# A change to a kernel

A Trainium2 kernel in Tile. Each change is traced through the code before it is run; then its result is given, and at the end why.

## The reference

~~~python
import numpy as np
import jax
import jax.numpy as jnp
def _softmax(x, axis=-1):
    return jax.nn.softmax(x, axis=axis)
def _gelu(x):
    return jax.nn.gelu(x, approximate=True)
def _silu(x):
    return jax.nn.silu(x)
def _sigmoid(x):
    return jax.nn.sigmoid(x)
def _layernorm(x, axis=-1, eps=1e-05):
    m = jnp.mean(x, axis=axis, keepdims=True)
    v = jnp.var(x, axis=axis, keepdims=True)
    return (x - m) / jnp.sqrt(v + eps)
def _scatter_add(tgt, idx, src, axis=0):
    return tgt.at[idx].add(src)
def _segment_sum(src, seg, n):
    return jax.ops.segment_sum(src, seg, n)
kernel_name = 'mk_seq_postln_d1_jaxref_r8_c759ae'
def setup_inputs(seed: int=0):
    np.random.seed(seed)
    _w = jnp.asarray
    def _L0_attn_setup():
        import jax, jax.numpy as jnp
        import numpy as np
        D_MODEL = 128
        N_HEADS = 16
        WINDOW = 32
        SEQ = 512
        BATCH = 1
        NEG_INF = -1e+30
        key = jax.random.key(seed)
        ks = jax.random.split(key, 5)
        scale = 0.02
        inp = {'x': jax.random.normal(ks[0], (BATCH, SEQ, D_MODEL), jnp.float32)}
        for i, name in enumerate(['Wq', 'Wk', 'Wv', 'Wo']):
            inp[name] = jax.random.normal(ks[1 + i], (D_MODEL, D_MODEL), jnp.float32) * scale
        for name in ['bq', 'bk', 'bv', 'bo']:
            inp[name] = jnp.zeros((D_MODEL,), jnp.float32)
        return inp
    _L0_attn_in = _L0_attn_setup()
    def _L0_ffn_setup():
        import jax, jax.numpy as jnp
        import numpy as np
        B, S, D, E, F, TOP_K = (4, 256, 128, 8, 512, 2)
        key = jax.random.key(seed)
        k0, k1, k2, k3 = jax.random.split(key, 4)
        init = lambda k, shape, fan: (jax.random.normal(k, shape, jnp.float32) / np.sqrt(fan)).astype(jnp.float32)
        return {'x': jax.random.normal(k0, (B, S, D), jnp.float32), 'gate_w': init(k1, (D, E), D), 'w1': init(k2, (E, D, F), D), 'b1': jnp.zeros((E, F), jnp.float32), 'w2': init(k3, (E, F, D), F), 'b2': jnp.zeros((E, D), jnp.float32)}
    _L0_ffn_in = _L0_ffn_setup()
    _d = {'L0_attn_x': _L0_attn_in['x'], 'L0_attn_Wq': _L0_attn_in['Wq'], 'L0_attn_bq': _L0_attn_in['bq'], 'L0_attn_Wk': _L0_attn_in['Wk'], 'L0_attn_bk': _L0_attn_in['bk'], 'L0_attn_Wv': _L0_attn_in['Wv'], 'L0_attn_bv': _L0_attn_in['bv'], 'L0_attn_Wo': _L0_attn_in['Wo'], 'L0_attn_bo': _L0_attn_in['bo'], 'L0_ffn_gate_w': _L0_ffn_in['gate_w'], 'L0_ffn_w1': _L0_ffn_in['w1'], 'L0_ffn_b1': _L0_ffn_in['b1'], 'L0_ffn_w2': _L0_ffn_in['w2'], 'L0_ffn_b2': _L0_ffn_in['b2']}
    _x0 = _d['L0_attn_x']
    _d['L0_attn_x'] = jax.random.normal(jax.random.fold_in(jax.random.key(seed), 1), (32, 256, 128), dtype=_x0.dtype)
    del _x0
    return _d
def reference(L0_attn_x, L0_attn_Wq, L0_attn_bq, L0_attn_Wk, L0_attn_bk, L0_attn_Wv, L0_attn_bv, L0_attn_Wo, L0_attn_bo, L0_ffn_gate_w, L0_ffn_w1, L0_ffn_b1, L0_ffn_w2, L0_ffn_b2):
    def _L0_attn_ref(x, Wq, bq, Wk, bk, Wv, bv, Wo, bo):
        import jax, jax.numpy as jnp
        import numpy as np
        D_MODEL = 128
        N_HEADS = 16
        WINDOW = 32
        SEQ = 512
        BATCH = 1
        NEG_INF = -1e+30
        B, S, D = x.shape
        H = N_HEADS
        hd = D // H
        q = (x @ Wq + bq).reshape(B, S, H, hd).transpose(0, 2, 1, 3)
        k = (x @ Wk + bk).reshape(B, S, H, hd).transpose(0, 2, 1, 3)
        v = (x @ Wv + bv).reshape(B, S, H, hd).transpose(0, 2, 1, 3)
        scale = 1.0 / jnp.sqrt(jnp.asarray(hd, x.dtype))
        scores = jnp.einsum('bhqd,bhkd->bhqk', q, k) * scale
        i = jnp.arange(S)[:, None]
        j = jnp.arange(S)[None, :]
        allowed = (j <= i) & (i - j < WINDOW)
        scores = jnp.where(allowed, scores, NEG_INF)
        attn = jax.nn.softmax(scores, axis=-1)
        out = jnp.einsum('bhqk,bhkd->bhqd', attn, v)
        out = out.transpose(0, 2, 1, 3).reshape(B, S, D)
        return out @ Wo + bo
    def _L0_ffn_ref(x, gate_w, w1, b1, w2, b2):
        import jax, jax.numpy as jnp
        import numpy as np
        B, S, D, E, F, TOP_K = (4, 256, 128, 8, 512, 2)
        b, s, d = x.shape
        e = gate_w.shape[1]
        xf = x.reshape(-1, d)
        t = xf.shape[0]
        logits = xf @ gate_w
        top_w, top_idx = jax.lax.top_k(logits, TOP_K)
        top_w = jax.nn.softmax(top_w.astype(jnp.float32), axis=-1).astype(x.dtype)
        combine = jnp.zeros((t, e), x.dtype).at[jnp.arange(t)[:, None], top_idx].add(top_w)
        h = jax.nn.gelu(jnp.einsum('td,edf->tef', xf, w1) + b1, approximate=False)
        y = jnp.einsum('tef,efd->ted', h, w2) + b2
        out = jnp.einsum('ted,te->td', y, combine)
        return out.reshape(b, s, d)
    x = L0_attn_x
    x = _layernorm(x + _L0_attn_ref(x, L0_attn_Wq, L0_attn_bq, L0_attn_Wk, L0_attn_bk, L0_attn_Wv, L0_attn_bv, L0_attn_Wo, L0_attn_bo), axis=-1)
    x = _layernorm(x + _L0_ffn_ref(x, L0_ffn_gate_w, L0_ffn_w1, L0_ffn_b1, L0_ffn_w2, L0_ffn_b2), axis=-1)
    return x
_drawn_inputs = setup_inputs
def setup_inputs(seed=0):
    import zlib
    import numpy as np
    out = dict(_drawn_inputs(seed))
    spreads = {'L0_attn_bq': (0.0, 0.8),
     'L0_attn_bk': (0.0, 0.8),
     'L0_attn_bv': (0.0, 0.1),
     'L0_attn_bo': (0.0, 0.1),
     'L0_ffn_b1': (0.0, 0.1),
     'L0_ffn_b2': (0.0, 0.1)}
    factors = {'L0_attn_Wq': 7.801, 'L0_attn_Wk': 7.443}
    for name, (base, spread) in spreads.items():
        noise = np.random.default_rng([zlib.crc32(name.encode()), seed]).standard_normal(out[name].shape)
        drawn = base * np.exp(spread * noise) if base else spread * noise
        out[name] = jnp.asarray(drawn.astype(out[name].dtype))
    for name, factor in factors.items():
        out[name] = (out[name] * factor).astype(out[name].dtype)
    return out
~~~

## The kernel

This version passes the check below.

~~~python
import math
from contextlib import ExitStack
import concourse.bass as bass
import concourse.tile as tile
from concourse import mybir
from concourse.bass import ts
from concourse.masks import make_identity
from concourse._compat import with_exitstack
F32 = mybir.dt.float32
AF = mybir.ActivationFunctionType
ALU = mybir.AluOpType
AX = mybir.AxisListType
PSUM = bass.MemoryType.PSUM
P = 128
TB = 512
NT = TB // P
W = 32
NEG = -1.0e30
EPS = 1e-5
def bcast(ap, axis, n):
    ap = ap.unsqueeze(axis)
    shape = list(ap.shape)
    shape[axis] = n
    return ap.to_broadcast(shape)
@with_exitstack
def attention_moe_kernel(
    ctx: ExitStack,
    tc: tile.TileContext,
    x: bass.AP,
    Wq: bass.AP,
    bq: bass.AP,
    Wk: bass.AP,
    bk: bass.AP,
    Wv: bass.AP,
    bv: bass.AP,
    Wo: bass.AP,
    bo: bass.AP,
    gate_w: bass.AP,
    w1: bass.AP,
    b1: bass.AP,
    w2: bass.AP,
    b2: bass.AP,
    out: bass.AP,
):
    nc = tc.nc
    B, S, D = x.shape
    E, _, F = w1.shape
    H = 16
    HD = D // H
    HG = P // W
    NG = H // HG
    NB = S // W
    SB = TB // S
    NBLK = B * S // TB
    FC = F // P
    SCALE = 1.0 / math.sqrt(HD)
    xf = x.rearrange("b s d -> (b s) d").rearrange("(n j p) d -> n p j d", j=NT, p=P)
    of = out.rearrange("b s d -> (b s) d").rearrange("(n j p) d -> n p j d", j=NT, p=P)
    const = ctx.enter_context(tc.tile_pool(name="const", bufs=1))
    io = ctx.enter_context(tc.tile_pool(name="io", bufs=3))
    p2 = ctx.enter_context(tc.tile_pool(name="p2", bufs=2))
    small = ctx.enter_context(tc.tile_pool(name="small", bufs=3))
    ps_m = ctx.enter_context(tc.tile_pool(name="ps_m", bufs=1, space=PSUM))
    ps_s = ctx.enter_context(tc.tile_pool(name="ps_s", bufs=1, space=PSUM))
    ps_h = ctx.enter_context(tc.tile_pool(name="ps_h", bufs=2, space=PSUM))
    ps_y = ctx.enter_context(tc.tile_pool(name="ps_y", bufs=1, space=PSUM))
    def load_x(i):
        xt = io.tile([P, NT, D], F32, tag="x", name=f"x_{i}")
        nc.sync.dma_start(xt, xf[i])
        return xt
    x_next = load_x(0)
    wq_sb = const.tile([P, D], F32, name="wq_sb")
    wk_sb = const.tile([P, D], F32, name="wk_sb")
    wv_sb = const.tile([P, D], F32, name="wv_sb")
    wo_sb = const.tile([P, D], F32, name="wo_sb")
    for t, src in ((wq_sb, Wq), (wk_sb, Wk), (wv_sb, Wv), (wo_sb, Wo)):
        nc.sync.dma_start(t, src)
    NR = E * FC + 3
    rows = const.tile([NR, P], F32, name="rows")
    nc.scalar.dma_start(rows[0 : E * FC, :], b1.rearrange("e (c f) -> (e c) f", f=P))
    for n, src in enumerate((bq, bk, bv)):
        r = E * FC + n
        nc.scalar.dma_start(rows[r : r + 1, :], src.unsqueeze(0))
    bo_bc = const.tile([P, D], F32, name="bo_bc")
    nc.scalar.dma_start(bo_bc, bo.partition_broadcast(P))
    gate_sb = const.tile([P, E], F32, name="gate_sb")
    nc.scalar.dma_start(gate_sb, gate_w)
    b2_sb = const.tile([E, D], F32, name="b2_sb")
    nc.scalar.dma_start(b2_sb, b2)
    w1_sb = const.tile([P, E, F], F32, name="w1_sb")
    w2_sb = const.tile([P, E, FC, D], F32, name="w2_sb")
    for e in range(E):
        nc.sync.dma_start(w1_sb[:, e, :], w1[e])
        nc.sync.dma_start(w2_sb[:, e, :, :], w2[e].rearrange("(c p) d -> p c d", p=P))
    ident = const.tile([P, P], F32, name="ident")
    make_identity(nc, ident)
    eps_t = const.tile([P, 1], F32, name="eps_t")
    nc.gpsimd.memset(eps_t, EPS)
    amask = const.tile([P, NB, 2 * W], F32, name="amask")
    nc.gpsimd.memset(amask, 0.0)
    for j in range(HG):
        m = amask[j * W : (j + 1) * W]
        nc.gpsimd.affine_select(
            out=m, in_=m, compare_op=ALU.is_gt, fill=NEG, base=0,
            pattern=[[0, NB], [1, 2 * W]], channel_multiplier=-1,
        )
        nc.gpsimd.affine_select(
            out=m, in_=m, compare_op=ALU.is_ge, fill=NEG, base=W,
            pattern=[[0, NB], [-1, 2 * W]], channel_multiplier=1,
        )
    nc.gpsimd.memset(amask[:, 0, 0:W], NEG)
    vmask = const.tile([P, NG, HG, HD], F32, name="vmask")
    nc.gpsimd.memset(vmask, 1.0)
    nc.gpsimd.affine_select(
        out=vmask, in_=vmask, compare_op=ALU.is_ge, fill=0.0, base=0,
        pattern=[[0, NG], [-W, HG], [0, HD]], channel_multiplier=1,
    )
    nc.gpsimd.affine_select(
        out=vmask, in_=vmask, compare_op=ALU.is_ge, fill=0.0, base=W - 1,
        pattern=[[0, NG], [W, HG], [0, HD]], channel_multiplier=-1,
    )
    qm4 = const.tile([P, NG, HG], F32, name="qm4")
    nc.gpsimd.memset(qm4, 1.0)
    nc.gpsimd.affine_select(
        out=qm4, in_=qm4, compare_op=ALU.is_ge, fill=0.0, base=0,
        pattern=[[-W, NG], [-HD, HG]], channel_multiplier=1,
    )
    nc.gpsimd.affine_select(
        out=qm4, in_=qm4, compare_op=ALU.is_ge, fill=0.0, base=HD - 1,
        pattern=[[W, NG], [HD, HG]], channel_multiplier=-1,
    )
    qmask = const.tile([P, HG], F32, name="qmask")
    nc.vector.tensor_reduce(qmask, qm4.rearrange("p g h -> p h g"), AX.X, ALU.add)
    rev = const.tile([P, E], F32, name="rev")
    nc.gpsimd.iota(rev, pattern=[[-1, E]], base=E, channel_multiplier=0,
                   allow_small_or_imprecise_dtypes=True)
    bias_ps = ps_m.tile([P, 512], F32, tag="m", name="bias_ps")
    nc.tensor.transpose(bias_ps[:, :NR], rows, ident[:NR, :NR])
    biases = const.tile([P, NR], F32, name="biases")
    nc.vector.tensor_copy(biases, bias_ps[:, :NR])
    bq_c, bk_c, bv_c = (biases[:, E * FC + n : E * FC + n + 1] for n in range(3))
    bqm = const.tile([P, HG], F32, name="bqm")
    nc.vector.tensor_scalar(bqm, qmask, bq_c, None, ALU.mult)
    def transpose_tiles(src, name):
        ps = ps_m.tile([P, TB], F32, tag="m", name=name)
        for j in range(NT):
            nc.tensor.transpose(ps[:, ts(j, P)], src[:, j, :], ident)
        return ps
    def layernorm(dst, src, name):
        st = small.tile([P, NT, 6], F32, tag="bn", name=f"bn_{name}")
        mv = small.tile([P, NT, 2], F32, tag="mv", name=f"mv_{name}")
        for j in range(NT):
            nc.vector.bn_stats(st[:, j, :], src[:, j, :])
            nc.vector.bn_aggr(mv[:, j, :], st[:, j, :])
        std = small.tile([P, NT], F32, tag="std", name=f"std_{name}")
        nc.scalar.activation(std, mv[:, :, 1], AF.Sqrt, bias=eps_t)
        rstd = small.tile([P, NT], F32, tag="rstd", name=f"rstd_{name}")
        nc.vector.reciprocal(rstd, std)
        for j in range(NT):
            nc.vector.tensor_scalar(
                dst[:, j, :], src[:, j, :], mv[:, j, 0:1], rstd[:, j : j + 1],
                ALU.subtract, ALU.mult,
            )
    def softmax(s, q_bd, kT, b, i):
        ps = ps_s.tile([P, NG, NB, 2 * W], F32, tag="s", name=f"s_ps_{i}_{b}")
        for n in range(NB):
            t0 = b * S + n * W
            for g in range(NG):
                rows_g = slice(g * W, (g + 1) * W)
                if n == 0:
                    keys = bcast(kT[rows_g, t0 : t0 + W], 1, 2)
                else:
                    keys = kT[rows_g, t0 - W : t0 + W]
                nc.tensor.matmul(
                    ps[:, g, n, :], q_bd[rows_g, b * NB + n, :, :], keys, start=True, stop=True
                )
        for g in range(NG):
            nc.vector.tensor_tensor(s[:, g], ps[:, g], amask, ALU.add)
        s3 = s.rearrange("p g n k -> p (g n) k")
        mx = small.tile([P, NG * NB], F32, tag="mx", name=f"mx_{i}_{b}")
        nc.vector.tensor_reduce(mx, s3, AX.X, ALU.max)
        nc.vector.tensor_tensor(s3, s3, bcast(mx, 2, 2 * W), ALU.subtract)
        nc.scalar.activation(s3, s3, AF.Exp, scale=SCALE)
        sm = small.tile([P, NG * NB], F32, tag="sm", name=f"sm_{i}_{b}")
        nc.vector.tensor_reduce(sm, s3, AX.X, ALU.add)
        rs = small.tile([P, NG * NB], F32, tag="rs", name=f"rs_{i}_{b}")
        nc.vector.reciprocal(rs, sm)
        nc.vector.tensor_tensor(s3, s3, bcast(rs, 2, 2 * W), ALU.mult)
    def attention(i, xt):
        x_ps = transpose_tiles(xt, f"x_ps_{i}")
        x4 = p2.tile([P, TB // W, HG, W], F32, tag="x4", name=f"x4_{i}")
        nc.scalar.copy(x4, bcast(x_ps.rearrange("p (n q) -> p n q", q=W), 2, HG))
        xT = x4[:, :, 0, :]
        q_ps = ps_m.tile([P, TB], F32, tag="m", name=f"q_ps_{i}")
        nc.tensor.matmul(q_ps, wq_sb, xT, start=True, stop=True)
        q_bd = p2.tile([P, TB // W, HG, W], F32, tag="q_bd", name=f"q_bd_{i}")
        for h in range(HG):
            nc.scalar.activation(
                q_bd[:, :, h, :], q_ps.rearrange("p (n q) -> p n q", q=W), AF.Identity,
                bias=bqm[:, h : h + 1], scale=qmask[:, h : h + 1],
            )
        k_ps = ps_m.tile([P, TB], F32, tag="m", name=f"k_ps_{i}")
        nc.tensor.matmul(k_ps, wk_sb, xT, start=True, stop=True)
        kT = p2.tile([P, TB], F32, tag="kT", name=f"kT_{i}")
        nc.scalar.activation(kT, k_ps, AF.Identity, bias=bk_c)
        v_bd = p2.tile([P, TB // W, D], F32, tag="v_bd", name=f"v_bd_{i}")
        for n4 in range(TB // W // 4):
            v_ps = ps_m.tile([P, 4, D], F32, tag="m", name=f"v_ps_{i}_{n4}")
            for n in range(4):
                xb = x4[:, 4 * n4 + n].rearrange("p h q -> p (h q)")
                nc.tensor.matmul(v_ps[:, n, :], xb, wv_sb, start=True, stop=True)
            nc.vector.tensor_tensor(
                v_bd[:, 4 * n4 : 4 * n4 + 4, :], v_ps,
                bcast(vmask.rearrange("p g h d -> p (g h d)"), 1, 4), ALU.mult,
            )
        aT = p2.tile([P, TB], F32, tag="aT", name=f"aT_{i}")
        for b in range(SB):
            s = p2.tile([P, NG, NB, 2 * W], F32, tag="s", name=f"s_{i}_{b}")
            softmax(s, q_bd, kT, b, i)
            pT = p2.tile([P, NG, NB * 2 * W], F32, tag="pT", name=f"pT_{i}_{b}")
            nc.vector.transpose(
                pT.rearrange("p g k -> p (g k)"), s.rearrange("p g n k -> p (g n k)")
            )
            a_ps = ps_m.tile([P, S], F32, tag="m", name=f"a_ps_{i}_{b}")
            for n in range(NB):
                for g in range(NG):
                    cols = min(2 * W, S - n * W)
                    nc.tensor.matmul(
                        a_ps[g * W : (g + 1) * W, n * W : n * W + cols],
                        v_bd[:, b * NB + n, g * W : (g + 1) * W],
                        pT[:, g, (2 * n + 1) * W : (2 * n + 1) * W + cols],
                        start=(n == 0), stop=(n == NB - 1), skip_group_check=True,
                    )
            nc.scalar.activation(aT[:, ts(b, S)], a_ps, AF.Identity, bias=bv_c)
        xb = p2.tile([P, NT, D], F32, tag="xb", name=f"xb_{i}")
        nc.gpsimd.tensor_tensor(xb, xt, bcast(bo_bc, 1, NT), ALU.add)
        o_ps = ps_m.tile([P, NT, D], F32, tag="m", name=f"o_ps_{i}")
        for j in range(NT):
            nc.tensor.matmul(o_ps[:, j, :], aT[:, ts(j, P)], wo_sb, start=True, stop=True)
        nc.vector.tensor_tensor(xb, o_ps, xb, ALU.add)
        x1 = p2.tile([P, NT, D], F32, tag="x1", name=f"x1_{i}")
        layernorm(x1, xb, f"a{i}")
        return x1
    def route(i, x1, x1T):
        def st(shape, tag):
            return small.tile(shape, F32, tag=tag, name=f"{tag}_{i}")
        full = [P, NT, E]
        g_ps = ps_m.tile(full, F32, tag="m", name=f"g_ps_{i}")
        for j in range(NT):
            nc.tensor.matmul(g_ps[:, j, :], x1T[:, ts(j, P)], gate_sb, start=True, stop=True)
        lg = st(full, "lg")
        nc.vector.tensor_copy(lg, g_ps)
        def first_of_greatest(vals, n):
            m = st([P, NT], f"m{n}")
            nc.vector.tensor_reduce(m, vals, AX.X, ALU.max)
            k = st(full, f"k{n}")
            nc.vector.tensor_tensor(k, vals, bcast(m, 2, E), ALU.is_equal)
            nc.vector.tensor_tensor(k, k, bcast(rev, 1, NT), ALU.mult)
            r = st([P, NT], f"r{n}")
            nc.vector.tensor_reduce(r, k, AX.X, ALU.max)
            nc.vector.tensor_tensor(k, k, bcast(r, 2, E), ALU.is_equal)
            return m, k
        m1, k1 = first_of_greatest(lg, 1)
        lg2 = st(full, "lg2")
        nc.vector.scalar_tensor_tensor(lg2, k1, NEG, lg, ALU.mult, ALU.add)
        m2, k2 = first_of_greatest(lg2, 2)
        e2 = st([P, NT], "e2")
        nc.vector.tensor_tensor(e2, m2, m1, ALU.subtract)
        nc.scalar.activation(e2, e2, AF.Exp)
        c1 = st([P, NT], "c1")
        nc.vector.tensor_scalar(c1, e2, 1.0, None, ALU.add)
        nc.vector.reciprocal(c1, c1)
        c2 = st([P, NT], "c2")
        nc.vector.tensor_tensor(c2, e2, c1, ALU.mult)
        comb = st(full, "comb")
        nc.vector.tensor_tensor(comb, k1, bcast(c1, 2, E), ALU.mult)
        nc.vector.tensor_tensor(k2, k2, bcast(c2, 2, E), ALU.mult)
        nc.vector.tensor_tensor(comb, comb, k2, ALU.add)
        ct_ps = ps_m.tile([E, TB], F32, tag="m", name=f"ct_ps_{i}")
        for j in range(NT):
            nc.tensor.transpose(ct_ps[:, ts(j, P)], comb[:, j, :], ident)
        ct = p2.tile([E, TB], F32, tag="ct", name=f"ct_{i}")
        nc.scalar.copy(ct, ct_ps)
        b_ps = ps_m.tile([P, NT, D], F32, tag="m", name=f"b_ps_{i}")
        for j in range(NT):
            nc.tensor.matmul(b_ps[:, j, :], ct[:, ts(j, P)], b2_sb, start=True, stop=True)
        acc = p2.tile([P, NT, D], F32, tag="acc", name=f"acc_{i}")
        nc.vector.tensor_tensor(acc, b_ps, x1, ALU.add)
        return comb, acc
    def ffn(i, x1T, comb, acc):
        def hidden(e):
            h = p2.tile([P, FC, TB], F32, tag="h", name=f"h_{i}_{e}")
            for c in range(FC):
                ps = ps_h.tile([P, TB], F32, tag="h", name=f"h_ps_{i}_{e}_{c}")
                nc.tensor.matmul(ps, w1_sb[:, e, ts(c, P)], x1T, start=True, stop=True)
                nc.scalar.activation(
                    h[:, c, :], ps, AF.Gelu, bias=biases[:, e * FC + c : e * FC + c + 1]
                )
            return h
        h = hidden(0)
        for e in range(E):
            h_next = hidden(e + 1) if e + 1 < E else None
            y = ps_y.tile([P, NT, D], F32, tag="y", name=f"y_{i}_{e}")
            for j in range(NT):
                for c in range(FC):
                    nc.tensor.matmul(
                        y[:, j, :], h[:, c, ts(j, P)], w2_sb[:, e, c, :],
                        start=(c == 0), stop=(c == FC - 1),
                    )
            for j in range(NT):
                nc.vector.scalar_tensor_tensor(
                    acc[:, j, :], y[:, j, :], comb[:, j, e : e + 1], acc[:, j, :],
                    ALU.mult, ALU.add,
                )
            h = h_next
        o = io.tile([P, NT, D], F32, tag="o", name=f"o_{i}")
        layernorm(o, acc, f"f{i}")
        nc.sync.dma_start(of[i], o)
    def front(i):
        nonlocal x_next
        xt = x_next
        if i + 1 < NBLK:
            x_next = load_x(i + 1)
        x1 = attention(i, xt)
        x1T = p2.tile([P, TB], F32, tag="x1T", name=f"x1T_{i}")
        nc.scalar.copy(x1T, transpose_tiles(x1, f"x1_ps_{i}"))
        return x1T, *route(i, x1, x1T)
    ahead = front(0)
    for i in range(NBLK):
        now = ahead
        if i + 1 < NBLK:
            ahead = front(i + 1)
        ffn(i, *now)
_INS = [
    "L0_attn_x", "L0_attn_Wq", "L0_attn_bq", "L0_attn_Wk", "L0_attn_bk", "L0_attn_Wv",
    "L0_attn_bv", "L0_attn_Wo", "L0_attn_bo", "L0_ffn_gate_w", "L0_ffn_w1", "L0_ffn_b1",
    "L0_ffn_w2", "L0_ffn_b2",
]
def kernel(**inputs):
    import numpy as _np
    import concourse.bacc as _bacc
    import concourse.tile as _tile
    from concourse import mybir as _mybir
    from concourse.bass_utils import run_bass_kernel_spmd as _run
    nc = _bacc.Bacc("TRN2", target_bir_lowering=False, num_devices=1)
    arrays, args = {}, []
    for name in _INS:
        a = _np.ascontiguousarray(inputs[name])
        arrays[f"in_{name}_dram"] = a
        dt = _mybir.dt.from_np(a.dtype)
        args.append(nc.dram_tensor(f"in_{name}_dram", a.shape, dt, kind="ExternalInput").ap())
    shape = tuple(inputs["L0_attn_x"].shape)
    args.append(nc.dram_tensor("out_0_dram", shape, _mybir.dt.float32, kind="ExternalOutput").ap())
    with _tile.TileContext(nc) as tc:
        attention_moe_kernel(tc, *args)
    r = _run(nc, [arrays], core_ids=[0])
    return r.results[0]["out_0_dram"]
~~~

## The check

Each version is built for the chip and then run in the instruction-level simulator with its race detector on. The run must end, and the outputs must be finite and agree with the reference within bounds. A version can fail by a data race, a semaphore race, a deadlock, NaN or inf, wrong values, a read of memory that it has not written, or a refusal by the build. The simulator fills memory that was never written with NaN and refuses most reads of bytes that still belong to an earlier tile. Tile gives a tile its slot at its first write; tiles of one tag take their slots in the order in which the code first writes them, while other ready work may be reordered; a deadlock over slots is found when the kernel is built.

## Change 1, to the kernel above

~~~diff
--- before.py
+++ after.py
@@ -7,6 +7,10 @@
 from concourse.masks import make_identity
 from concourse._compat import with_exitstack
 F32 = mybir.dt.float32
+BF16 = mybir.dt.bfloat16
+I32 = mybir.dt.int32
+SP = mybir.EngineType.SP
+AFTER = mybir.DependencyInfo(mybir.DependencyClass.Sync, mybir.DependencyReason.DATA)
 AF = mybir.ActivationFunctionType
 ALU = mybir.AluOpType
 AX = mybir.AxisListType
@@ -14,9 +18,11 @@
 P = 128
 TB = 512
 NT = TB // P
+SEGMENTS = (7, 6, 3)
 W = 32
 NEG = -1.0e30
 EPS = 1e-5
+ROUND = 1.5 * 2.0**23
 def bcast(ap, axis, n):
     ap = ap.unsqueeze(axis)
     shape = list(ap.shape)
@@ -60,10 +66,26 @@
     io = ctx.enter_context(tc.tile_pool(name="io", bufs=3))
     p2 = ctx.enter_context(tc.tile_pool(name="p2", bufs=2))
     small = ctx.enter_context(tc.tile_pool(name="small", bufs=3))
+    keep = ctx.enter_context(tc.tile_pool(name="keep", bufs=1))
+    wpool = ctx.enter_context(tc.tile_pool(name="wpool", bufs=4))
+    dram = ctx.enter_context(tc.tile_pool(name="dram", bufs=1, space=bass.MemoryType.DRAM))
     ps_m = ctx.enter_context(tc.tile_pool(name="ps_m", bufs=1, space=PSUM))
     ps_s = ctx.enter_context(tc.tile_pool(name="ps_s", bufs=1, space=PSUM))
     ps_h = ctx.enter_context(tc.tile_pool(name="ps_h", bufs=2, space=PSUM))
     ps_y = ctx.enter_context(tc.tile_pool(name="ps_y", bufs=1, space=PSUM))
+    segs = []
+    for n in SEGMENTS:
+        R = n * TB // P + 1
+        nt = E * R + E
+        seg = dict(
+            first=sum(g["n"] for g in segs), n=n, R=R, nt=nt,
+            xs=dram.tile([nt, P, D], F32, name=f"xs_{len(segs)}"),
+            ys=dram.tile([nt, P, D], I32, name=f"ys_{len(segs)}"),
+            scatters=[], reads=[],
+        )
+        segs.append(seg)
+    seg_of = [g for g in segs for _ in range(g["n"])]
+    assert len(seg_of) == NBLK
     def load_x(i):
         xt = io.tile([P, NT, D], F32, tag="x", name=f"x_{i}")
         nc.sync.dma_start(xt, xf[i])
@@ -85,13 +107,15 @@
     nc.scalar.dma_start(bo_bc, bo.partition_broadcast(P))
     gate_sb = const.tile([P, E], F32, name="gate_sb")
     nc.scalar.dma_start(gate_sb, gate_w)
-    b2_sb = const.tile([E, D], F32, name="b2_sb")
-    nc.scalar.dma_start(b2_sb, b2)
-    w1_sb = const.tile([P, E, F], F32, name="w1_sb")
-    w2_sb = const.tile([P, E, FC, D], F32, name="w2_sb")
+    WC = F + FC * D + FC + D
+    wcat = dram.tile([E, P, WC], F32, name="wcat")
+    nc.sync.dma_start(wcat[:, :, 0:F], w1)
     for e in range(E):
-        nc.sync.dma_start(w1_sb[:, e, :], w1[e])
-        nc.sync.dma_start(w2_sb[:, e, :, :], w2[e].rearrange("(c p) d -> p c d", p=P))
+        nc.sync.dma_start(
+            wcat[e, :, F : F + FC * D].rearrange("p (c d) -> p c d", d=D),
+            w2[e].rearrange("(c p) d -> p c d", p=P),
+        )
+    nc.sync.dma_start(wcat[:, :, F + FC * D + FC :], b2.unsqueeze(1).to_broadcast([E, P, D]))
     ident = const.tile([P, P], F32, name="ident")
     make_identity(nc, ident)
     eps_t = const.tile([P, 1], F32, name="eps_t")
@@ -134,10 +158,34 @@
     rev = const.tile([P, E], F32, name="rev")
     nc.gpsimd.iota(rev, pattern=[[-1, E]], base=E, channel_multiplier=0,
                    allow_small_or_imprecise_dtypes=True)
+    cnt_f = const.tile([P, 2, P], F32, name="cnt_f")
+    nc.gpsimd.memset(cnt_f, 1.0)
+    nc.gpsimd.affine_select(
+        out=cnt_f[:, 0, :], in_=cnt_f[:, 0, :], compare_op=ALU.is_gt, fill=0.0, base=0,
+        pattern=[[1, P]], channel_multiplier=-1,
+    )
+    cnt_w = const.tile([P, 2, P], BF16, name="cnt_w")
+    nc.vector.tensor_copy(cnt_w, cnt_f)
+    tri = const.tile([1, E + 1, E + 1], F32, name="tri")
+    nc.gpsimd.memset(tri, 1.0)
+    nc.gpsimd.affine_select(
+        out=tri, in_=tri, compare_op=ALU.is_ge, fill=0.0, base=0,
+        pattern=[[1, E + 1], [-1, E + 1]], channel_multiplier=0,
+    )
+    RMAX = 23
+    iota_r = const.tile([1, RMAX], F32, name="iota_r")
+    nc.gpsimd.iota(iota_r, pattern=[[1, RMAX]], base=0, channel_multiplier=0,
+                   allow_small_or_imprecise_dtypes=True)
+    zero_t = const.tile([P, D], F32, name="zero_t")
+    nc.gpsimd.memset(zero_t, 0.0)
     bias_ps = ps_m.tile([P, 512], F32, tag="m", name="bias_ps")
     nc.tensor.transpose(bias_ps[:, :NR], rows, ident[:NR, :NR])
     biases = const.tile([P, NR], F32, name="biases")
     nc.vector.tensor_copy(biases, bias_ps[:, :NR])
+    nc.scalar.dma_start(
+        wcat[:, :, F + FC * D : F + FC * D + FC].rearrange("e p c -> p e c"),
+        biases[:, 0 : E * FC].rearrange("p (e c) -> p e c", c=FC),
+    )
     bq_c, bk_c, bv_c = (biases[:, E * FC + n : E * FC + n + 1] for n in range(3))
     bqm = const.tile([P, HG], F32, name="bqm")
     nc.vector.tensor_scalar(bqm, qmask, bq_c, None, ALU.mult)
@@ -238,22 +286,42 @@
         for j in range(NT):
             nc.tensor.matmul(o_ps[:, j, :], aT[:, ts(j, P)], wo_sb, start=True, stop=True)
         nc.vector.tensor_tensor(xb, o_ps, xb, ALU.add)
-        x1 = p2.tile([P, NT, D], F32, tag="x1", name=f"x1_{i}")
+        x1 = keep.tile([P, NT, D], F32, name=f"x1_{i}")
         layernorm(x1, xb, f"a{i}")
         return x1
+    def no_dep(ins, others, reason):
+        for o in others:
+            tc.declare_no_dep(ins.ins, o.ins, reason=reason)
+    def after(ins, others, reason):
+        for o in others:
+            tc.add_manual_dep(ins.ins, o.ins.name, AFTER, reason=reason)
+    for g in segs:
+        for e in range(E):
+            nc.sync.dma_start(g["xs"][E * g["R"] + e], zero_t)
+        base = const.tile([P, E + 1], F32, name=f"base_{g['first']}")
+        nc.gpsimd.iota(base, pattern=[[g["R"] * P, E + 1]], base=0, channel_multiplier=0,
+                       allow_small_or_imprecise_dtypes=True)
+        g["base"] = base
+        done = const.tile([1, E + 1], F32, name=f"done_{g['first']}")
+        nc.gpsimd.iota(done, pattern=[[g["R"], E + 1]], base=0, channel_multiplier=0,
+                       allow_small_or_imprecise_dtypes=True)
+        g["done"] = done
     def route(i, x1, x1T):
-        def st(shape, tag):
-            return small.tile(shape, F32, tag=tag, name=f"{tag}_{i}")
+        g = seg_of[i]
+        last = i == g["first"] + g["n"] - 1
+        def st(shape, tag, dtype=F32):
+            return small.tile(shape, dtype, tag=tag, name=f"{tag}_{i}")
         full = [P, NT, E]
         g_ps = ps_m.tile(full, F32, tag="m", name=f"g_ps_{i}")
         for j in range(NT):
             nc.tensor.matmul(g_ps[:, j, :], x1T[:, ts(j, P)], gate_sb, start=True, stop=True)
         lg = st(full, "lg")
         nc.vector.tensor_copy(lg, g_ps)
+        kk = st([P, 2, NT, E], "kk")
         def first_of_greatest(vals, n):
             m = st([P, NT], f"m{n}")
             nc.vector.tensor_reduce(m, vals, AX.X, ALU.max)
-            k = st(full, f"k{n}")
+            k = kk[:, n - 1]
             nc.vector.tensor_tensor(k, vals, bcast(m, 2, E), ALU.is_equal)
             nc.vector.tensor_tensor(k, k, bcast(rev, 1, NT), ALU.mult)
             r = st([P, NT], f"r{n}")
@@ -264,55 +332,192 @@
         lg2 = st(full, "lg2")
         nc.vector.scalar_tensor_tensor(lg2, k1, NEG, lg, ALU.mult, ALU.add)
         m2, k2 = first_of_greatest(lg2, 2)
+        mb = st(full, "mb", BF16)
+        nc.vector.tensor_tensor(mb, k1, k2, ALU.add)
+        r_ps = ps_m.tile([P, NT + 1, E], F32, tag="m", name=f"r_ps_{i}")
+        nc.tensor.matmul(
+            r_ps[:, 0:NT, :], cnt_w[:, 0, :], mb, start=True, stop=False, skip_group_check=True
+        )
+        for j in range(NT):
+            nc.tensor.matmul(
+                r_ps[:, j + 1 : NT + 1, :], cnt_w[:, 1, :], bcast(mb[:, j, :], 1, NT - j),
+                start=False, stop=(j == NT - 1), skip_group_check=True,
+            )
+        base = g["base"]
+        pos = st(full, "pos")
+        nc.vector.tensor_tensor(pos, r_ps[:, 0:NT, :], bcast(base[:, 0:E], 1, NT), ALU.add)
+        nbase = const.tile([P, E + 1], F32, name=f"base_{i}_next")
+        nc.vector.tensor_tensor(nbase[:, 0:E], base[:, 0:E], r_ps[:, NT, :], ALU.add)
+        nc.vector.tensor_copy(nbase[:, E : E + 1], base[:, E : E + 1])
+        g["base"] = nbase
+        nc.vector.tensor_tensor(kk, kk, bcast(pos, 1, 2), ALU.mult)
+        rows = keep.tile([P, 2, NT], I32, name=f"rows_{i}")
+        with nc.allow_low_precision(reason="whole numbers below 2**24"):
+            nc.vector.tensor_reduce(rows, kk, AX.X, ALU.add)
+        new = []
+        xs_rows = g["xs"].rearrange("n p d -> (n p) d")
+        for j in range(NT):
+            for n in range(2):
+                ins = nc.gpsimd.indirect_dma_start(
+                    xs_rows, bass.IndirectOffsetOnAxis(ap=rows[:, n, j : j + 1], axis=0),
+                    x1[:, j, :], None,
+                )
+                no_dep(ins, g["scatters"] + new + g["reads"], "rows of their own")
+                new.append(ins)
+        g["late"] = new
+        g["scatters"] = g["scatters"] + new
         e2 = st([P, NT], "e2")
         nc.vector.tensor_tensor(e2, m2, m1, ALU.subtract)
         nc.scalar.activation(e2, e2, AF.Exp)
-        c1 = st([P, NT], "c1")
-        nc.vector.tensor_scalar(c1, e2, 1.0, None, ALU.add)
-        nc.vector.reciprocal(c1, c1)
-        c2 = st([P, NT], "c2")
-        nc.vector.tensor_tensor(c2, e2, c1, ALU.mult)
-        comb = st(full, "comb")
-        nc.vector.tensor_tensor(comb, k1, bcast(c1, 2, E), ALU.mult)
-        nc.vector.tensor_tensor(k2, k2, bcast(c2, 2, E), ALU.mult)
-        nc.vector.tensor_tensor(comb, comb, k2, ALU.add)
-        ct_ps = ps_m.tile([E, TB], F32, tag="m", name=f"ct_ps_{i}")
-        for j in range(NT):
-            nc.tensor.transpose(ct_ps[:, ts(j, P)], comb[:, j, :], ident)
-        ct = p2.tile([E, TB], F32, tag="ct", name=f"ct_{i}")
-        nc.scalar.copy(ct, ct_ps)
-        b_ps = ps_m.tile([P, NT, D], F32, tag="m", name=f"b_ps_{i}")
-        for j in range(NT):
-            nc.tensor.matmul(b_ps[:, j, :], ct[:, ts(j, P)], b2_sb, start=True, stop=True)
-        acc = p2.tile([P, NT, D], F32, tag="acc", name=f"acc_{i}")
-        nc.vector.tensor_tensor(acc, b_ps, x1, ALU.add)
-        return comb, acc
-    def ffn(i, x1T, comb, acc):
-        def hidden(e):
-            h = p2.tile([P, FC, TB], F32, tag="h", name=f"h_{i}_{e}")
-            for c in range(FC):
-                ps = ps_h.tile([P, TB], F32, tag="h", name=f"h_ps_{i}_{e}_{c}")
-                nc.tensor.matmul(ps, w1_sb[:, e, ts(c, P)], x1T, start=True, stop=True)
-                nc.scalar.activation(
-                    h[:, c, :], ps, AF.Gelu, bias=biases[:, e * FC + c : e * FC + c + 1]
-                )
-            return h
-        h = hidden(0)
-        for e in range(E):
-            h_next = hidden(e + 1) if e + 1 < E else None
-            y = ps_y.tile([P, NT, D], F32, tag="y", name=f"y_{i}_{e}")
-            for j in range(NT):
+        c = keep.tile([P, 2, NT], F32, name=f"c_{i}")
+        nc.vector.tensor_scalar(c[:, 0], e2, 1.0, None, ALU.add)
+        nc.vector.reciprocal(c[:, 0], c[:, 0])
+        nc.vector.tensor_tensor(c[:, 1], e2, c[:, 0], ALU.mult)
+        return x1, rows, c, select(i, g, last)
+    def select(i, g, last):
+        n = i - g["first"]
+        if last:
+            m = 2 * TB // P * g["n"] + E - 1 - g.get("taken", 0)
+        else:
+            m = 2 * TB // P if n else 0
+        if not m:
+            return None
+        g["taken"] = g.get("taken", 0) + m
+        def st(shape, tag, dtype=F32):
+            return small.tile(shape, dtype, tag=tag, name=f"{tag}_{i}")
+        row = [1, E + 1]
+        q = st(row, "q")
+        shift = (P - 1) / (2 * P)
+        nc.vector.tensor_scalar(
+            q, g["base"][0:1], 1.0 / P, shift if last else -shift, ALU.mult, ALU.add
+        )
+        nc.vector.tensor_scalar(q, q, ROUND, None, ALU.add)
+        nc.vector.tensor_scalar(q, q, ROUND, None, ALU.subtract)
+        a = st(row, "a")
+        nc.vector.tensor_tensor(a, q, g["done"], ALU.subtract)
+        ta = st([1, E + 1, E + 1], "ta")
+        nc.vector.tensor_tensor(ta, tri, bcast(a, 1, E + 1), ALU.mult)
+        c = st(row, "cum")
+        nc.vector.tensor_reduce(c, ta, AX.X, ALU.add)
+        v = st(row, "v")
+        nc.vector.tensor_tensor(v, q, c, ALU.subtract)
+        dv = st([1, E], "dv")
+        nc.vector.tensor_tensor(dv, v[:, 1:], v[:, 0:E], ALU.subtract)
+        G = st([1, RMAX, E], "G")[:, 0:m, :]
+        nc.vector.tensor_tensor(
+            G, bcast(c[:, 0:E], 1, m), bcast(iota_r[:, 0:m], 2, E), ALU.is_le
+        )
+        sel = small.tile([1, 2, RMAX], I32, tag="sel", name=f"sel_{i}")
+        with nc.allow_low_precision(reason="whole numbers below 2**24"):
+            nc.vector.tensor_reduce(sel[:, 0, 0:m], G[:, :, 0 : E - 1], AX.X, ALU.add)
+        nc.vector.tensor_tensor(G, G, bcast(dv, 1, m), ALU.mult)
+        t = st([1, RMAX], "t")[:, 0:m]
+        nc.vector.tensor_reduce(t, G, AX.X, ALU.add)
+        nc.vector.scalar_tensor_tensor(
+            sel[:, 1, 0:m], t, v[:, 0:1], iota_r[:, 0:m], ALU.add, ALU.add
+        )
+        if last:
+            tail = small.tile([1, E], I32, tag="tail", name=f"tail_{i}")
+            nc.vector.tensor_copy(tail, g["base"][0:1, 0:E])
+            xs_rows = g["xs"].rearrange("n p d -> (n p) d")
+            for e in range(E):
+                r = nc.values_load(
+                    tail[0:1, e : e + 1], engines=[SP], min_val=0, max_val=(g["nt"] - 1) * P,
+                    skip_runtime_bounds_check_because="counts of a segment's tokens bound it",
+                )
+                ins = nc.sync.dma_start(xs_rows[bass.ds(r, P), :], zero_t)
+                no_dep(ins, g["scatters"] + g["reads"], "rows after all tokens of the expert")
+                g["scatters"] = g["scatters"] + [ins]
+                g["late"] = g["late"] + [ins]
+        else:
+            d = st(row, "d")
+            nc.vector.tensor_tensor(d, a, c, ALU.subtract)
+            nc.vector.tensor_scalar(d, d, float(m), 0.0, ALU.add, ALU.max)
+            nc.vector.tensor_tensor(d, d, a, ALU.min)
+            nd = const.tile(row, F32, name=f"done_{i}_next")
+            nc.vector.tensor_tensor(nd, d, g["done"], ALU.add)
+            g["done"] = nd
+        return sel, m
+    def experts(i, sel, m, later):
+        g = seg_of[i]
+        for r0 in range(0, m, 2):
+            k = min(2, m - r0)
+            ws, ids = [], []
+            xg = p2.tile([P, 2, D], F32, tag="xg", name=f"xg_{i}_{r0}", bufs=4)
+            for r in range(r0, r0 + k):
+                e = nc.values_load(
+                    sel[0:1, 0, r : r + 1], engines=[SP], min_val=0, max_val=E - 1,
+                    skip_runtime_bounds_check_because="at most seven comparisons are summed",
+                )
+                w = wpool.tile([P, WC], F32, tag="w", name=f"w_{i}_{r}")
+                nc.sync.dma_start(w, wcat[bass.ds(e, 1)].rearrange("o p f -> (o p) f"))
+                ws.append(w)
+                t = nc.values_load(
+                    sel[0:1, 1, r : r + 1], engines=[SP], min_val=0, max_val=g["nt"] - 1,
+                    skip_runtime_bounds_check_because="counts of a segment's tokens bound it",
+                )
+                ids.append(t)
+                ins = nc.sync.dma_start(
+                    xg[:, r - r0, :], g["xs"][bass.ds(t, 1)].rearrange("o p d -> (o p) d")
+                )
+                no_dep(ins, later, "tiles of earlier blocks' rows")
+                after(ins, [o for o in g["scatters"] if o not in later], "rows of the tile")
+                g["reads"].append(ins)
+            xT_ps = ps_y.tile([P, 2 * P], F32, tag="y", name=f"xT_ps_{i}_{r0}")
+            for n in range(k):
+                nc.tensor.transpose(xT_ps[:, ts(n, P)], xg[:, n, :], ident)
+            xT = p2.tile([P, 2 * P], F32, tag="xT", name=f"xT_{i}_{r0}")
+            nc.scalar.copy(xT[:, 0 : k * P], xT_ps[:, 0 : k * P])
+            hs = []
+            for n in range(k):
+                h_ps = ps_h.tile([P, FC, P], F32, tag="h", name=f"h_ps_{i}_{r0}_{n}")
+                h = p2.tile([P, FC, P], F32, tag="h", name=f"h_{i}_{r0}_{n}", bufs=3)
                 for c in range(FC):
                     nc.tensor.matmul(
-                        y[:, j, :], h[:, c, ts(j, P)], w2_sb[:, e, c, :],
+                        h_ps[:, c, :], ws[n][:, ts(c, P)], xT[:, ts(n, P)],
+                        start=True, stop=True,
+                    )
+                for c in range(FC):
+                    b = F + FC * D + c
+                    nc.scalar.activation(
+                        h[:, c, :], h_ps[:, c, :], AF.Gelu, bias=ws[n][:, b : b + 1]
+                    )
+                hs.append(h)
+            y_ps = ps_y.tile([P, 2, D], F32, tag="y", name=f"y_ps_{i}_{r0}")
+            y = p2.tile([P, 2, D], F32, tag="y", name=f"y_{i}_{r0}", bufs=3)
+            for n in range(k):
+                for c in range(FC):
+                    nc.tensor.matmul(
+                        y_ps[:, n, :], hs[n][:, c, :], ws[n][:, F + c * D : F + (c + 1) * D],
                         start=(c == 0), stop=(c == FC - 1),
                     )
-            for j in range(NT):
+                nc.vector.tensor_tensor(
+                    y[:, n, :], y_ps[:, n, :], ws[n][:, WC - D : WC], ALU.add
+                )
+            for n in range(k):
+                ins = nc.sync.dma_start(
+                    g["ys"][bass.ds(ids[n], 1)].rearrange("o p d -> (o p) d"), y[:, n, :].bitcast(I32)
+                )
+                no_dep(ins, g.setdefault("writes", []), "tiles of their own")
+                g["writes"].append(ins)
+    def combine(i, x1, rows, c):
+        g = seg_of[i]
+        ys_rows = g["ys"].rearrange("n p d -> (n p) d")
+        yg = p2.tile([P, NT, 2, D], F32, tag="yg", name=f"yg_{i}")
+        acc = p2.tile([P, NT, D], F32, tag="acc", name=f"acc_{i}")
+        for j in range(NT):
+            for n in range(2):
+                ins = nc.gpsimd.indirect_dma_start(
+                    yg[:, j, n, :].bitcast(I32), None, ys_rows,
+                    bass.IndirectOffsetOnAxis(ap=rows[:, n, j : j + 1], axis=0),
+                )
+                after(ins, g["writes"], "rows of all tiles")
+        for j in range(NT):
+            for n in range(2):
                 nc.vector.scalar_tensor_tensor(
-                    acc[:, j, :], y[:, j, :], comb[:, j, e : e + 1], acc[:, j, :],
-                    ALU.mult, ALU.add,
-                )
-            h = h_next
+                    acc[:, j, :], yg[:, j, n, :], c[:, n, j : j + 1],
+                    acc[:, j, :] if n else x1[:, j, :], ALU.mult, ALU.add,
+                )
         o = io.tile([P, NT, D], F32, tag="o", name=f"o_{i}")
         layernorm(o, acc, f"f{i}")
         nc.sync.dma_start(of[i], o)
@@ -324,13 +529,26 @@
         x1 = attention(i, xt)
         x1T = p2.tile([P, TB], F32, tag="x1T", name=f"x1T_{i}")
         nc.scalar.copy(x1T, transpose_tiles(x1, f"x1_ps_{i}"))
-        return x1T, *route(i, x1, x1T)
+        return route(i, x1, x1T)
+    pending, waiting = [], []
     ahead = front(0)
     for i in range(NBLK):
-        now = ahead
+        *tokens, round_ = ahead
+        waiting.append((i, *tokens))
+        g = seg_of[i]
+        later = []
         if i + 1 < NBLK:
             ahead = front(i + 1)
-        ffn(i, *now)
+            later = g["late"] if seg_of[i + 1] is g else []
+        if round_:
+            experts(i, *round_, later)
+        rest = g["first"] + g["n"] - i
+        for _ in range(-(-len(pending) // rest)):
+            combine(*pending.pop(0))
+        if i == g["first"] + g["n"] - 1:
+            pending, waiting = pending + waiting, []
+    for t in pending:
+        combine(*t)
 _INS = [
     "L0_attn_x", "L0_attn_Wq", "L0_attn_bq", "L0_attn_Wk", "L0_attn_bk", "L0_attn_Wv",
     "L0_attn_bv", "L0_attn_Wo", "L0_attn_bo", "L0_ffn_gate_w", "L0_ffn_w1", "L0_ffn_b1",
~~~

### Trace

1. Hunks in order.
 - Header: BF16, I32, SP, AFTER, SEGMENTS, ROUND.
 - Pools: `keep`, `wpool` (4), `dram`; per segment DRAM tiles `xs`, `ys`.
 - Weights: `w1_sb`, `w2_sb`, `b2_sb` become DRAM `wcat` rows of WC = 512+512+4+128 = 1156.
 - Constants: `cnt_w`, `tri`, `iota_r`, `zero_t`, and the bias columns stored to `wcat`.
 - `x1` moves to `keep`; helpers `no_dep`, `after`; zero tiles, `base`, `done`.
 - `route`: ranks in `r_ps` (tag m), `rows`, scatters, weights `c`.
 - `select`: picks (expert, tile) pairs. `experts`: gathers tiles, runs the FFN, stores `ys`. `combine`: row gathers, layernorm.
 - Driver: `later`, `pending`, `waiting`.

2. Segment sizes. NBLK = 32*256/512 = 16 = 7+6+3. R = 29, 25, 13. One expert holds at most n*512 = (R-1)*128 tokens, since a token's two choices differ. A 128-row tail after them ends at R*128 at most. The region therefore never runs into the next expert's, and nt = 8R+8 leaves 8 spare tiles.

3. `wcat` coverage. Columns 0:512 come from w1, 512:1024 from w2 as (c d), 1024:1028 from `biases`, 1028:1156 from b2 repeated over partitions. `biases[f, e*FC+c]` is b1[e, c*128+f], which is what `ws[n][:, b : b + 1]` wants for chunk c. Every column has a writer before the first `w` load.

4. Rank matmuls in one bank. `cnt_f[:, 0, :]` keeps 1 where m - p > 0, so out[m] counts earlier tokens. The first matmul has start=True over slots 0..3 and clears the bank's bits. j=0 writes slots 1..4: 1..3 accumulate, and slot 4 has a clear bit and is overwritten. j=1 adds to 2..4, j=3 to slot 4 only. Slot 4 is the block total on every partition. The Trainium skill's PSUM page states this add-or-overwrite rule per bit, and all these outputs span all partitions. Operands are both bf16 with values 0 and 1, hence exact.

5. Does `kk * pos` destroy k1/k2 before use? `mb` and `lg2` are written earlier and tracked. Later code uses only m1, m2 and e2. The sum over E has one nonzero term, at most 8*29*128 = 29696, exact in fp32 and then int32. `allow_low_precision` covers the reduce. Indices in one scatter are unique, so the rule against repeated destination rows holds.

6. `select` rounding. Non-last: base/128 - 127/256; fraction 127/128 leaves .496 and rounds down, fraction 0 gives -.496 and rounds to k. That is floor. Last: fraction 1/128 gives .504, rounding up; 0 gives .496, rounding down. That is ceil. Adding 1.5*2^23 rounds to whole numbers, in two separate instructions.

7. Selection. `tri[x,y]` is 1 for y <= x, so c is an inclusive prefix sum. For slot r in expert e, tile = v[e]+r = q[e]-c[e]+r = done[e]+(r-c[e-1]). G telescopes dv from v[0] to v[e]. For r >= c[7] the result is 8R + (r-c[7]), a spare tile, with expert 7.

8. Counts. n=0: m=0. n=1: ready floors are at least 16-7 = 9, and 8 are taken. n in the middle: at least 8(n+1)-7 ready against 8n taken in total; still enough, so no spare tile is read early. Last: 56+7-40 = 23, 48+7-32 = 23, 24+7-8 = 23, equal to RMAX. Ceil total lies in 8n..8n+7, so at most 7 spare tiles, all distinct. `d` = clamp(m-(c-a), 0, a) updates `done` correctly.

9. Unwritten rows in `xs`? A non-last round reads only floor tiles, full through block i. The last round reads ceil tiles, whose remainder is covered by the tail write of `zero_t` at `bass.ds(r, P)`. Spare tiles are written by `g["xs"][E * g["R"] + e], zero_t`. No NaN row reaches the matmuls.

10. Do the dropped dependencies hide a conflict? `experts(i)` is traced after `front(i+1)`. `later` is block i+1's scatters (and tails if it is last), whose rows start at or above base, beyond every floor tile. All other scatters get `after(...)`, a Sync edge. At a segment's last block `later` is [], so every scatter and tail is waited for. Scatters skip waiting for earlier `reads`: those tiles were full already, so the rows are disjoint. Spare-tile zeros precede the first scatter by tracked overlap, and reads wait on that scatter. DMA completion is not queue-ordered, and the Sync edges do not rely on it.

11. `ys`: stores go to distinct tiles, declared free of one another by `no_dep`. `combine` of a segment runs only after its last `experts`, when `g["writes"]` is complete, and `after(ins, g["writes"], ...)` covers them. Every token row lies in a stored tile. `pending` drains: 7 over six iterations beginning with ceil(7/6) = 2, and rest = 1 empties it; the last 3 run after the loop.

12. PSUM: m 1 bank, s 4, h 2 (2048 B each), y 1 makes 8. `xT_ps` and `y_ps` share one slot: the copy frees xT before y_ps is first written, and the adds free y_ps before the next xT_ps. `y_ps` group n=0 is finished before n=1's start clears bits.

13. SBUF bytes.
 - p2: 5*16384 + 6*4096 + 2048 + 6144 + 3072 + 8192 = 125952.
 - io 12288; keep 32768+1024 = 33792; wpool 4640*4 = 18560.
 - const: 9024 fixed, 19 bases at 64 = 1216, 13 dones at 64 = 832: 11072.
 - small: (576+864+1760)*3 = 9600.
 - Sum 211264 against about 208 KiB. It fits with about 1,500 B to spare, assuming 32-byte padding; any scratch in `make_identity` is not printed.

14. Slot cycles. A round takes two `w` of 4, one `xg` of 4, two `h` of 3, one `y` of 3. `w` of round k+2 waits for round k's bias add; `y` of round k+3 waits for round k's store. No store waits on a later load, so no cycle forms. `sel` has three slots and two in use. SP registers held from `values_load` to the stores are few per round; their allocation is not printed.

15. Arithmetic of `combine`: yg*c0 + x1, then + yg*c1, with b2 added in `y`. c0 = 1/(1+e2), c1 = e2*c0, matching the softmax of two. `y_ps` and `w` operands are one PSUM and one SBUF. Indirect DMAs are issued from gpsimd, as required.

16. Weighing. No printed line yields a fault. The riskiest new access is the tile read from `xs` while block i+1's scatters fly; it is closed by floor selection together with `after(ins, [o for o in g["scatters"] if o not in later], ...)`. Remaining doubt lies in the margin of about 1,500 B and in the builder's handling of registers. A pass is expected.

Verdict before the run: it passes the check (chance of passing: 77 in 100).

### Result

The version passed the check. It also gave the right result on a Trainium2 chip.

## Why change 1 passed

A near version produced NaN or inf:

~~~text
NonfiniteError: xs_0_87 has 6016 nan elements, 36.71875%
~~~

From that version to this one:

~~~diff
--- before.py
+++ after.py
@@ -11,4 +11,5 @@
 I32 = mybir.dt.int32
 SP = mybir.EngineType.SP
+AFTER = mybir.DependencyInfo(mybir.DependencyClass.Sync, mybir.DependencyReason.DATA)
 AF = mybir.ActivationFunctionType
 ALU = mybir.AluOpType
@@ -80,5 +81,5 @@
             first=sum(g["n"] for g in segs), n=n, R=R, nt=nt,
             xs=dram.tile([nt, P, D], F32, name=f"xs_{len(segs)}"),
-            ys=dram.tile([nt, P, D], F32, name=f"ys_{len(segs)}"),
+            ys=dram.tile([nt, P, D], I32, name=f"ys_{len(segs)}"),
             scatters=[], reads=[],
         )
@@ -292,4 +293,7 @@
         for o in others:
             tc.declare_no_dep(ins.ins, o.ins, reason=reason)
+    def after(ins, others, reason):
+        for o in others:
+            tc.add_manual_dep(ins.ins, o.ins.name, AFTER, reason=reason)
     for g in segs:
         for e in range(E):
@@ -458,4 +462,5 @@
                 )
                 no_dep(ins, later, "tiles of earlier blocks' rows")
+                after(ins, [o for o in g["scatters"] if o not in later], "rows of the tile")
                 g["reads"].append(ins)
             xT_ps = ps_y.tile([P, 2 * P], F32, tag="y", name=f"xT_ps_{i}_{r0}")
@@ -492,5 +497,5 @@
             for n in range(k):
                 ins = nc.sync.dma_start(
-                    g["ys"][bass.ds(ids[n], 1)].rearrange("o p d -> (o p) d"), y[:, n, :]
+                    g["ys"][bass.ds(ids[n], 1)].rearrange("o p d -> (o p) d"), y[:, n, :].bitcast(I32)
                 )
                 no_dep(ins, g.setdefault("writes", []), "tiles of their own")
@@ -503,8 +508,9 @@
         for j in range(NT):
             for n in range(2):
-                nc.gpsimd.indirect_dma_start(
-                    yg[:, j, n, :], None, ys_rows,
+                ins = nc.gpsimd.indirect_dma_start(
+                    yg[:, j, n, :].bitcast(I32), None, ys_rows,
                     bass.IndirectOffsetOnAxis(ap=rows[:, n, j : j + 1], axis=0),
                 )
+                after(ins, g["writes"], "rows of all tiles")
         for j in range(NT):
             for n in range(2):
~~~

The weak point is the tile load `xg[:, r - r0, :], g["xs"][bass.ds(t, 1)]`. Its rows come from several scatters, and those scatters are declared free of each other by `no_dep(ins, g["scatters"] + new + g["reads"], ...)`. The load is also freed from block i+1's scatters by `no_dep(ins, later, ...)`. That second claim is sound: a non-last round picks only tiles already full through block i.

The older scatters must still have landed, and `after(ins, [o for o in g["scatters"] if o not in later], "rows of the tile")` adds a Sync edge to each of them.

The near version lacks that line. Its message gives 6016 NaN elements as 36.71875 %, which makes 16384 elements in all: one [128, 128] tile, with 47 whole rows of 128 not yet written. So a tile was read before some of its rows had been scattered.

Likely the declared independence left the load tied only to the newest writers, and `later` then dropped those. The tracker's code is not printed.

The completion rule is on a skill page: DMAs are ordered only by waiting for the earlier one's full completion count. The I32 view of `ys` and the edges in `combine` also differ, but the message does not name `ys`.

The trace in hindsight. The forecast was right. Step 10 decided it: it tied the load to all scatters outside `later` through `after(...)` and showed by the floor selection that block i+1's rows are disjoint. Step 16 named that same access and line as the riskiest.

Recounted: the 23 (expert, tile) picks in each segment's last block, the 16384-element tile, the eight PSUM banks and the byte total of 211264 all hold. 

Steps 13 and 14 rested on lines not printed: padding, scratch in `make_identity`, and SP register allocation. The pass settles that the build accepts both the margin of about 1,500 B and the registers.

The trace did not ask why `ys` is I32. The I32 view was not run separately.

To carry over. When scattered DMA writes to one DRAM tensor are declared independent and a later load is also freed from the newest of them, check that the load is still ordered after every older write whose rows it may read, by an explicit synchronising edge or through another access that waits for that write and that the load waits on.
